# A change to a kernel

A Trainium2 kernel in raw Bass. Each change is traced through the code before it is run; then its result is given, and at the end why.

## The inputs

From the reference program:

~~~python
kernel_name = 'mk_gnn_ffn_d1_gnn_r8_ab3d14'
~~~

The reference program's inputs, by name, type and shape:

~~~text
x: float32 [12500, 256]
src: int32 [212500]
dst: int32 [212500]
L0_gnn_W: float32 [256, 256]
L0_gnn_att_src: float32 [4, 64]
L0_gnn_att_dst: float32 [4, 64]
L0_gnn_bias: float32 [256]
L0_gnn_ln_gamma: float32 [256]
L0_gnn_ln_beta: float32 [256]
L0_ffn_Wr: float32 [256, 8]
L0_ffn_br: float32 [8]
L0_ffn_W1: float32 [8, 256, 512]
L0_ffn_b1: float32 [8, 512]
L0_ffn_W2: float32 [8, 512, 256]
L0_ffn_b2: float32 [8, 256]
L0_ffn_gamma: float32 [256]
L0_ffn_beta: float32 [256]
~~~

## The kernel

This version passes the check below. Parts that the changes do not touch are left out, as marked.

~~~python
from contextlib import ExitStack
import math
import concourse.bass as bass
from concourse import mybir
F32 = mybir.dt.float32
BF16 = mybir.dt.bfloat16
I16 = mybir.dt.int16
I32 = mybir.dt.int32
U32 = mybir.dt.uint32
ALU = mybir.AluOpType
ACT = mybir.ActivationFunctionType
X = mybir.AxisListType.X
P = 128
TILES = 14
EARLY = 10
ACT_TILES = 4
# ... lines 17 to 24 left out
RING = 4
# ... lines 26 to 32 left out
GROUP = 512
# ... lines 34 to 43 left out
class At:
    def __init__(self, k, mul, off):
        self.k, self.mul, self.off = k, mul, off
    def number(self, lead=0):
        return self.k * self.mul + (self.off + lead)
    def slot(self, lead=0, ring=None):
        return (self.off + lead) % (ring or self.mul)
    def landed(self, dmas, lead=0, ring=None):
        ring = ring or self.mul
        return self.k * (16 * dmas * (self.mul // ring)) + 16 * dmas * ((self.off + lead) // ring + 1)
class Ticks:
    def __init__(self, sem, names, back):
        self.sem, self.names, self.back, self.at = sem, names.split(), back, 0
# ... lines 57 to 61 left out
    def value(self, name, at, lead=0):
        n = len(self.names)
        return at.k * (n * at.mul) + ((at.off + lead + self.back) * n + self.names.index(name) + 1)
    def wait(self, eng, name, at, lead=0):
        eng.wait_ge(self.sem, self.value(name, at, lead))
# ... lines 67 to 74 left out
        self.at = self.names.index(ahead[0]) if ahead else 0
# ... lines 76 to 82 left out
        self.at = n if then else 0
def build(nc, x, src_t, dst, W, att_src, att_dst, g_bias, g_gamma, g_beta, Wr, br, W1, b1, W2, b2,
          f_gamma, f_beta, out, N, E):
    D = x.shape[1]
    H, C = att_src.shape
    NE, _, F = W1.shape
    KD, KF = D // P, F // P
    chunks, STEPS, BLOCKS, GROUPS = sizes(N, E)
# ... lines 91 to 93 left out
    TW = AD + H
# ... lines 95 to 104 left out
    QB = GROUP // P
# ... lines 106 to 114 left out
    with ExitStack() as ctx:
        def sb(name, shape, dt=F32):
            return ctx.enter_context(nc.sbuf_tensor(name, shape, dt))
        def sem(name):
            return ctx.enter_context(nc.semaphore(name))
        bank = [ctx.enter_context(nc.psum_tensor(f"bank{i}", [P, 512], F32)) for i in range(8)]
# ... lines 121 to 129 left out
        ones = sb("ones", [P, P])
# ... lines 131 to 161 left out
        rows = sb("rows", [P, RING, TILES, TW])
# ... lines 163 to 209 left out
        wr_sb = sb("wr_sb", [P, KD, NE])
        rt = sb("rt", [1, 16, NE])
        top_i = sb("top_i", [1, NE], U32)
        top_ii = sb("top_ii", [1, NE], I32)
        wtop = sb("wtop", [P, 2])
        b1_sb = sb("b1_sb", [P, 2, KF])
        b2_sb = sb("b2_sb", [P, 2, D])
        b2_w = sb("b2_w", [P, D])
        fst = sb("fst", [P, QB, 6])
        fmv = sb("fmv", [P, QB, 2])
        ft = sb("ft", [P, QB])
        fv = sb("fv", [P, QB])
        fh = sb("fh", [P, QB])
        fq = sb("fq", [P, QB])
        flat_msg = msg[:, :, :, :].rearrange("p a t c -> p (a t c)")
        flat_rows = rows[:, :, :, :].rearrange("p a t c -> p (a t c)")
        flat_oh = oh[:, :, :, :].rearrange("p a t n -> p (a t n)")
        def part(flat, at, *shape):
            names = "abcd"[:len(shape)]
            assert at + math.prod(shape) <= flat.shape[1]
            return flat[:, at:at + math.prod(shape)].rearrange(
                f"p ({' '.join(names)}) -> p {' '.join(names)}", **dict(zip(names, shape)))
        n_in, n_row, n_xT = PAIR_RING * 2 * D, PAIR_RING * 2 * TW, 4 * KD * P
        x_in = part(flat_msg, 0, PAIR_RING, 2, D)
        row_out = part(flat_msg, n_in, PAIR_RING, 2, TW)
        xT = part(flat_msg, n_in + n_row, 2, 2, KD, P)
        w_att = part(flat_msg, n_in + n_row + n_xT, KD, 2, D)
        hT = part(flat_msg, 0, 2 * KF, GROUP)
        fxn = part(flat_msg, 2 * TILES * HC1 - 3 * QB * D, 3, QB, D)
        assert 2 * TILES * HC1 - 3 * QB * D >= max(TILES * HC1, 2 * KF * GROUP)
        slot_size, n_w = TILES * TW, 2 * KD * F
        EP = chunks * TILES
        wide = flat_rows[:, 0:EP].bitcast(I32)
        x_idx = flat_oh[:, 0:chunks * TILES].bitcast(I32)
        assert 2 * EP <= GATHERS * TW
        x_parts = [slice(i, min(i + X_BATCH, chunks)) for i in range(0, chunks, X_BATCH)]
        x_ring = X_SLOT * (RING - 1) // X_BATCH
        slot_parts = X_SLOT // X_BATCH
# ... lines 248 to 262 stand in the diff
        s_x = [sem(f"s_x{i}") for i in range(PAIR_RING)]
        s_tab = [sem(f"s_tab{i}") for i in range(PAIR_RING)]
        s_pad = sem("s_pad")
        s_sched = sem("s_sched")
        s_wide = sem("s_wide")
        s_narrow = sem("s_narrow")
# ... lines 269 to 272 left out
        s_win = [sem(f"s_win{i}") for i in range(RING)]
        s_xidx = sem("s_xidx")
        s_xrow = [sem(f"s_xrow{i}") for i in range(x_ring)]
        s_xsrc = [sem(f"s_xsrc{i}") for i in range(x_ring)]
        s_xrest = sem("s_xrest")
        s_xe = [sem(f"s_xe{i}") for i in range(2)]
# ... lines 279 to 285 stand in the diff
        s_stored = sem("s_stored")
        s_const = sem("s_const")
        s_pool = sem("s_pool")
        s_setup = sem("s_setup")
        s_once = sem("s_once")
        s_exp = sem("s_exp")
# ... lines 292 to 294 left out
        s_sp_held = sem("s_sp_held")
# ... lines 296 to 299 left out
        MSGS = [f"msg{i}" for i in range((TILES - ACT_TILES) // 2)]
        dve2 = Ticks(sem("dve2"), """
# ... lines 302 to 306 left out
        act2 = Ticks(sem("act2"), """oh_b* we we_act carry msgs0 ln2 y2 asrc^ msgs rexp acc carried nT oh* xrow xT wself selfm ln1 y1 xln xrstd""", 6)
        pe2 = Ticks(sem("pe2"), "nodemax* agg lT^ nT xrow xT lastT^ turned^ expand* carry half", 6)
        fin = At(0, 1, 0)
# ... lines 310 to 312 left out
        HID = [f"h{i}" for i in range(2 * KF)]
        def each(name, n=4):
            return " ".join(f"{name}_{i}" for i in range(n))
# ... lines 316 to 323 left out
        psX = [bank[i][:, :].rearrange("p (b k n) -> p b k n", b=2, k=KD) for i in (0, 1)]
        psH = [bank[i][:, 0:D + 2 * H] for i in (2, 3, 6, 7)]
        psW = bank[4][:, 0:D + 2 * H]
        psS = bank[5]
        psT, psR, psM = bank[0][0:SR, 0:P], bank[0][:, P:P + SR], bank[0][:, P + SR:P + 4 * SR]
        psO = [bank[i][:, :].bitcast(BF16)[:, 0:TILES // 2 * P] for i in (1, 2)]
        psE = bank[3][:, 0:3 * 2 * H * TILES]
        psA = bank[4][:, 0:HC1]
        psC = bank[5][0:1, 0:AW]
        psXT = [bank[5][:, 320:320 + P], bank[6][:, 328:328 + P]]
        psXR = bank[6][:, 64:64 + D + H]
        psV = bank[6][:, 0:TILES * H].rearrange("p (t h) -> p t h", h=H)
        psN = bank[7][:, 0:KD * (P + 1)].rearrange("p (k n) -> p k n", k=KD)
        psU = [bank[i][:, :] for i in range(PF)]
        psAl, psGa = [u[:, 0:HG] for u in psU], [u[:, HG:] for u in psU]
        psBe = [bank[i][:, :].rearrange("p (m n) -> p m n", m=2) for i in (4, 5)]
        psY = [bank[i][:, :].rearrange("p (q d) -> p q d", d=D) for i in (6, 7)]
        N_ATT = 3
        N_WX = N_ATT + 1
        N_LOWS = N_WX + 10
        N_DIAG = N_LOWS + 1 + 2 * 9 + 4
# ... lines 345 to 354 stand in the diff
        block = ctx.enter_context(nc.Block())
        def row(v):
            return v.rearrange("(a d) -> a d", a=1)
        def head_cols(ap):
            return ap.rearrange("p (h c) -> p h c", h=H)
        def over(ap, n):
            return ap.unsqueeze(len(ap.shape)).to_broadcast([*ap.shape, n])
        def hold(eng, counted, at=None):
            if at is None or not isinstance(at.k, int):
                eng.sem_inc(counted, 1)
        def four(k, step):
            for j in range(RING):
                step(At(k, RING, j + 1), -2, 5)
        def far_rounds(eng, total, step, long=False, left=0):
            end = left * RING + 3
            with eng.If(total > SURE * RING + 3):
                with eng.Fori(SURE - left, (STEPS - 3) // RING - left, WALK) as far:
                    with eng.If(far * RING + end < total):
                        with nc.Fori(far, far + WALK, engines=[eng.engine], hint_back_edge=long) as k:
# ... lines 374 to 376 left out
        def walk(eng, total, step, long=False, **final):
            early = eng.value_load(tot_i[0:1, 1:2], min_val=(SURE - 1) * RING + 3, max_val=STEPS - RING)
            for j in range(-4, 1):
                step(At(0, RING, j), -j, 5)
            for n in range(1, (SURE - 1) * RING + 1):
                step(At(0, RING, n), -2, 5)
            far_rounds(eng, total, step, long, left=1)
            for j in range(RING):
                step(At(early // RING, RING, j + 1), -2, 5, **(final if j == RING - 1 else {}))
        def among(lo, hi):
            return [lo <= lag <= hi for lag in (-2, -1, 0, 1, 2, 3, 4, 5)]
        def behind(total):
            return [At(total // RING, RING, j) for j in (1, 2, 3)]
        def each_pair(begin, end):
            return [At(p // PAIR_RING, PAIR_RING, p % PAIR_RING) for p in range(begin, end)]
        def pair_ahead(c):
            return (c - X_AHEAD) * PAIRS // chunks
        def stage(c):
            c = (c + x_turn * X_BATCH) % (x_ring * X_BATCH)
            return (c // X_SLOT + 1) * slot_size + c % X_SLOT * D
        def parts_of(slot):
            return [len(x_parts) - x_ring + (slot - 1) * slot_parts + j for j in range(slot_parts)]
        def x_rows_out(part):
            return (x_src.rearrange("(q i) d -> q (i d)", i=chunks)[:, part.start * D:part.stop * D],
                    flat_rows[:, bass.ds(stage(part.start), (part.stop - part.start) * D)])
# ... lines 402 to 411 left out
        def steps_to_run(eng):
            eng.wait_ge(s_setup, N_SETUP)
            return eng.value_load(tot_i[0:1, 0:1], min_val=SURE * RING + 3, max_val=STEPS)
        @block.sync
        def _(sp):
            sp.dma_start(wx[:, :, 0:D], W.rearrange("(k p) n -> p k n", p=P)).then_inc(s_w, 16)
            def load_pair(at, lead):
                sp.dma_start(x_in[:, at.slot(lead), :, :],
                             x[bass.ds(at.number(lead) * PAIR, PAIR), :].rearrange("(p b) d -> p b d", b=2))\
                  .then_inc(s_x[at.slot(lead)], 16)
            for b in range(3):
                load_pair(At(0, PAIR_RING, 0), b)
            sp.wait_ge(s_setup, 1)
# ... lines 425 to 427 left out
            for i, v in enumerate((g_bias, g_gamma, g_beta)):
                sp.dma_start(g_aff[:, i, :], row(v).to_broadcast([P, D])).then_inc(s_aff, 16)
            sp.dma_start(wr_sb[:, :, :], Wr.rearrange("(k p) e -> p k e", p=P)).then_inc(s_fwr, 16)
            sp.dma_start(rt[:, 0, :], row(br)).then_inc(s_fwr, 16)
            def store_pair(at, lead):
                p1_act.wait(sp, "lg1", at, lead)
                hold(sp, s_sp_held, at)
                sp.dma_start(table[bass.ds(at.number(lead) * PAIR, PAIR), :].rearrange("(p b) c -> p b c", b=2),
                             row_out[:, at.slot(lead), :, :]).then_inc(s_tab[at.slot(lead)], 16)
            def store_x(i):
                landed = sum(p.stop - p.start for p in x_parts[i % x_ring:i + 1:x_ring])
                sp.wait_ge(s_xrow[i % x_ring], 16 * landed)
                hold(sp, s_sp_held)
                sp.dma_start(*x_rows_out(x_parts[i])).then_inc(s_xsrc[i % x_ring], 16)
            def pair(at, more, stores=True):
                if more:
                    p1_pe.wait(sp, "T*", at, -2)
                    hold(sp, s_sp_held, at)
                    p1_dve.wait(sp, "stats*", at, -2)
                    hold(sp, s_sp_held, at)
# ... lines 448 to 464 left out
            def load_edges(at):
                slot = at.slot(1)
                c = entry(1, at, 5, chunks - 1)
                sp.dma_start(idx[slot][:, :], src_t[bass.ds(c * P, P), :]).then_inc(s_idx[slot], 16)
            def load_dst(slot, c):
                sp.dma_start(dst_s[:, slot, :], dst16.rearrange("(t o e) -> t o e", o=1, e=P)
                             [bass.ds(c * TILES, TILES), :, :].to_broadcast([TILES, R5, P])).then_inc(s_dst[slot], 16)
                sp.dma_start(dst_b[:, slot, :], dst16.rearrange("(a e) -> a e", e=CHUNK)
                             [bass.ds(c, 1), :].to_broadcast([P, CHUNK])).then_inc(s_dst[slot], 16)
            def load_window(at, lead):
                slot = at.slot(lead)
                w = entry(0, at, lead, N)
                sp.dma_start(tab_w[:, slot, :], table[bass.ds(w, P), :]).then_inc(s_win[slot], 16)
                sp.dma_start(x_w[:, slot, :], x[bass.ds(w, P), :]).then_inc(s_win[slot], 16)
            def store_xn(at, slot):
                w = entry(0, at, 0, N)
                sp.dma_start(xn_rows[bass.ds(w, P), :], xn[:, slot, :]).then_inc(s_xn, 16)
                sp.dma_start(xn_cols[:, :, bass.ds(w, P)].rearrange("k p n -> p k n"), xn_t[:, slot, :, :])\
                  .then_inc(s_xn, 16)
            def load_x(slot, c):
                sp.dma_start(xe[:, slot, :], x_src[bass.ds(c * P, P), :]).then_inc(s_xe[slot], 16)
            def step(at, lo, hi):
                before, prev, own, ahead, far, to_row, to_turn, to_load = among(lo, hi)
                if to_load:
                    dve2.wait(sp, "xstat", at, -1)
                    hold(sp, s_sp_held, at)
                    pe2.wait(sp, "xT", at, -1)
                    hold(sp, s_sp_held, at)
                    load_x(at.slot(5, 2), entry(1, at, 5, chunks - 1))
                if ahead:
                    sp.wait_ge(s_rows[at.slot(1)], rows_landed(at, 1))
                    hold(sp, s_sp_held, at)
                    load_edges(at)
                if far:
                    dve2.wait(sp, "ohT^", at)
                    hold(sp, s_sp_held, at)
                    load_dst(at.slot(0, 2), entry(1, at, 4, chunks - 1))
                if prev:
                    sp.wait_ge(s_mid, at.k * (16 * RING) + 16 * (at.off + 1))
                    hold(sp, s_sp_held, at)
                if prev:
                    dve2.wait(sp, "xmid", at)
                    hold(sp, s_sp_held, at)
                    w = entry(0, at, -1, N)
                    sp.dma_start(x_mid[bass.ds(w, P), :], x_o[:, at.slot(-1, 2), 0:D]).then_inc(s_mid, 16)
                    if ahead:
                        load_window(at, 3)
                if before:
                    sp.wait_ge(s_xn, at.k * (32 * RING) + 32 * (at.off + 1))
                    hold(sp, s_sp_held, at)
                    dve2.wait(sp, "xn", at)
                    hold(sp, s_sp_held, at)
                    act2.wait(sp, "nT", at)
                    hold(sp, s_sp_held, at)
                    store_xn(At(at.k, at.mul, at.off - 2), at.slot(0, 2))
# ... lines 520 to 527 left out
            hold(sp, s_sp_held)
# ... lines 529 to 531 left out
            for j in range(RING):
                pairs(IDX_AT[j], IDX_AT[j + 1])
                c = sp.value_load(step_tab[0:1, 1, TAB_LEAD + j:TAB_LEAD + j + 1], min_val=0, max_val=chunks - 1)
                sp.dma_start(idx[j][:, :], src_t[bass.ds(c * P, P), :]).then_inc(s_idx[j], 16)
# ... lines 536 to 539 left out
            for i, p in enumerate(x_parts):
# ... lines 541 to 543 left out
            hold(sp, s_sp_held)
            for j in range(2):
                load_dst(j, sp.value_load(step_tab[0:1, 1, TAB_LEAD + j:TAB_LEAD + j + 1], min_val=0, max_val=chunks - 1))
            x_left(sp, range(len(x_parts) - x_ring, len(x_parts)))
            load_x(0, sp.value_load(step_tab[0:1, 1, TAB_LEAD:TAB_LEAD + 1], min_val=0, max_val=chunks - 1))
# ... lines 549 to 551 left out
            def loop_step(at, lo, hi):
                step(at, lo, hi)
                if lo >= 1:
                    load_window(At(0, RING, 0), RING - lo)
                if lo == 1:
                    for i, v in enumerate((f_gamma, f_beta)):
# ... lines 558 to 561 left out
                    for r, n in col_pads:
                        sp.dma_start(xn_cols[:, :, r:r + n].rearrange("k p n -> p k n"),
                                     zeros[:, 0:n].unsqueeze(1).to_broadcast([P, KD, n])).then_inc(s_pad, 16)
                if lo == 0:
                    sp.wait_ge(s_pad, 16 * (2 * len(pads) + len(col_pads)))
                    hold(sp, s_sp_held, at)
            walk(sp, total, loop_step)
            ahead_of_last, last, over_last = behind(total)
            step(ahead_of_last, -2, 0)
            def load_rows(at, lead, to, rows_of):
                sp.dma_start(to[:, at.slot(lead), :, :],
                             rows_of[bass.ds(at.number(lead) * GROUP, GROUP), :].rearrange("(q p) d -> p q d", p=P))\
                  .then_inc(s_fx[at.slot(lead)], 16)
            def load_cols(at, lead):
                sp.dma_start(fxT[:, at.slot(lead), :, :],
                             xn_cols[:, :, bass.ds(at.number(lead) * GROUP, GROUP)].rearrange("k p n -> p k n"))\
                  .then_inc(s_fx[at.slot(lead)], 16)
            def load_group(at, lead):
                load_cols(at, lead)
                load_rows(at, lead, fxn, xn_rows)
                load_rows(at, lead, fx, x_mid)
            dve2.wait(sp, MSGS[-1], last, -2)
            hold(sp, s_sp_held)
            act2.wait(sp, "msgs", last, -2)
# ... lines 586 to 591 stand in the diff
            for g in range(2):
                load_cols(At(0, 3, 0), g)
                load_rows(At(0, 3, 0), g, fxn, xn_rows)
            step(over_last, -2, -1)
            fin_act.wait(sp, "nT", fin)
            hold(sp, s_sp_held)
            sp.wait_ge(s_xn, (total + 2) * 32)
            hold(sp, s_sp_held)
            store_xn(last, 0)
            for slot in range(RING):
                for sem_, n in ((s_idx, (total + (RING - 1 + RING - 1 - slot)) // RING * 16),
                                (s_win, (total + (1 + RING - 1 - slot)) // RING * 32)):
                    sp.wait_ge(sem_[slot], n)
                    hold(sp, s_sp_held)
            for slot in range(2):
                sp.wait_ge(s_dst[slot], (total + (1 + 2 - slot)) // 2 * 32)
                hold(sp, s_sp_held)
                sp.wait_ge(s_xe[slot], (total + (RING - slot)) // 2 * 16)
                hold(sp, s_sp_held)
# ... lines 611 to 620 stand in the diff
                sp.dma_start(w2_sb[:, i, :, :],
                             W2[bass.ds(e, 1), :, :].rearrange("o (k p) f -> p (o k) f", p=P)).then_inc(s_fw2, 16)
                sp.dma_start(b2_sb[:, i, :], b2[bass.ds(e, 1), :].to_broadcast([P, D])).then_inc(s_fw2, 16)
            sp.wait_ge(s_mid, (total + 2) * 16)
            hold(sp, s_sp_held)
            sp.wait_ge(s_xn, (total + 3) * 32)
            hold(sp, s_sp_held)
            sp3.credit(sp)
            with sp.Fori(0, (GROUPS - 1) // 6) as k:
                for j in range(6):
                    at3, at2 = At(k * 2, 3, j), At(k * 3, 2, j)
                    dve3.wait(sp, "out", at2, -1)
                    hold(sp, s_sp_held)
                    load_group(at3, 2)
                    dve3.wait(sp, "out", at2)
                    hold(sp, s_sp_held)
                    sp.dma_start(out[bass.ds(at2.number() * GROUP, GROUP), :].rearrange("(q p) d -> p q d", p=P),
                                 fo[:, at2.slot(), :, :]).then_inc(s_stored, 16)
                    sp.wait_ge(s_stored, at2.k * 32 + 16 * (j + 1))
                    hold(sp, s_sp_held)
                    sp3.skip(sp, ["stored"], at2)
            last = At(0, 2, GROUPS - 1)
            dve3.wait(sp, "out", last)
            hold(sp, s_sp_held)
            tail = [(r, min(P, N - r)) for r in range((GROUPS - 1) * GROUP, N, P)]
            for q, (r, n) in enumerate(tail):
                sp.dma_start(out[r:r + n, :], fo[0:n, last.slot(), q, :]).then_inc(s_stored, 16)
            sp.wait_ge(s_stored, 16 * (GROUPS - 1 + len(tail)))
            for j in range(3):
                sp.wait_ge(s_fx[j], 48 * len([g for g in range(GROUPS + 1) if g % 3 == j]))
        @block.gpsimd
        def _(pool):
            pool.iota(iota_col[:, :], [[0, 1]], base=0, channel_multiplier=1,
                      allow_small_or_imprecise_dtypes=True).then_inc(s_const, 1)
            pool.memset(ones[:, :], 1.0).then_inc(s_const, 1)
# ... lines 656 to 662 left out
            def gather_x(c):
# ... lines 664 to 669 left out
                pool.indirect_dma_start(flat_rows[:, bass.ds(stage(c), D)], None, x,
                                        bass.IndirectOffsetOnAxis(ap=x_idx[:, c * TILES + GATHERS:(c + 1) * TILES], axis=0),
# ... lines 672 to 682 left out
            def gather(at, lo, hi, repeated=False, cell=0, tiles=GATHERS):
# ... lines 684 to 691 left out
                if not first_row:
                    act2.wait(pool, "msgs", at, -3)
                    hold(pool, s_granted, at)
                    dve2.wait(pool, MSGS[-1], at, -3)
# ... lines 696 to 703 left out
                for t in range(GATHERS):
# ... lines 705 to 709 left out
                    if t < tiles:
                        n = LAST_ROWS if tiles < GATHERS and t == tiles - 1 else P
                        pool.indirect_dma_start(rows[0:n, slot, t, :], None, table,
                                                bass.IndirectOffsetOnAxis(ap=idx[slot][0:n, t:t + 1], axis=0),
                                                bounds_check=None, oob_is_err=False).then_inc(s_rows[slot], 16)
            for n in range(-4, SURE * RING + 1):
                gather(At(0, RING, n), -n if n < 1 else -2, 5)
# ... lines 717 to 720 left out
            pool.wait_ge(s_once, 4)
            for g in range(GROUPS - 1):
                at, at3 = At(0, 2, g), At(0, 3, g)
                b11, b21 = [fxT[:, at3.slot(), k, 0:HG] for k in range(KD)]
                b12, b22 = [fxT[:, at3.slot(), k, HG:] for k in range(KD)]
                pool.wait_ge(s_fx[at3.slot()], at3.landed(3))
# ... lines 727 to 734 left out
        def _(pe):
# ... lines 736 to 750 left out
            pe.wait_ge(s_setup, N_ATT)
            for k in range(KD):
                mm = pe.matmul(psW[:, D:], ones[:, :], wx[:, k, D:], start=(k == 0), stop=(k == KD - 1))
            mm.then_inc(s_once, 1)
            pe.wait_ge(s_setup, N_WX)
# ... lines 756 to 771 left out
            pe.wait_ge(s_setup, N_LOWS)
            pe.matmul(psS[:, 0:256], ones[0:1, :], lows[0:1, 1, :], start=True, stop=True)
            pe.matmul(psS[:, 256:512], ones[0:1, :], lows[0:1, 2, :], start=True, stop=True).then_inc(s_once, 1)
            pairs(SCHED_AT[0], SCHED_AT[1])
            pe.wait_ge(s_setup, N_DIAG)
# ... lines 777 to 780 left out
            mm.then_inc(s_once, 1)
# ... lines 782 to 789 left out
            def step(at, lo, hi, late=True, before_carry=0):
                s, q = at.slot(0, 2), at.slot(-1, 2)
                before, prev, own, ahead, far, to_row, to_turn, to_load = among(lo, hi)
                def sums(tiles, of, lead):
                    for t in tiles:
                        if t == TILES - ACT_TILES:
                            act2.wait(pe, "msgs0", at, lead)
                        elif t == TILES - ACT_TILES // 2:
                            act2.wait(pe, "msgs", at, lead)
                        elif t % 2 == 0 and t // 2 < len(MSGS):
                            dve2.wait(pe, MSGS[t // 2], at, lead)
                        mm = pe.matmul(psA, oh[:, of, t, :], msg[:, of, t, :], start=(t == 0), stop=(t == TILES - 1))
                    return mm
                if ahead:
                    dve2.wait(pe, "LAST_LO*", at)
# ... lines 805 to 824 left out
                if before:
                    dve2.wait(pe, "xn", at)
                    dve2.wait(pe, "zsum", at, -1)
# ... lines 828 to 833 left out
                if to_row:
                    dve2.wait(pe, MSGS[-1], at)
# ... lines 836 to 841 left out
                if to_turn:
                    pe.wait_ge(s_xe[at.slot(4, 2)], at.landed(1, 4, 2))
                    dve2.wait(pe, MSGS[-1], at)
# ... lines 845 to 851 left out
                if far:
                    dve2.wait(pe, "LASTMAX^", at)
                    pe2.mark("lastT^", pe.matmul(psR, lastmax[:, :], ident[0:SR, 0:SR], start=True, stop=True))
                    dve2.wait(pe, "ohT^", at)
# ... lines 856 to 862 left out
                if ahead:
                    dve2.wait(pe, "LO*", at)
# ... lines 865 to 873 left out
                if prev:
                    dve2.wait(pe, "merged3", at)
# ... lines 876 to 880 left out
                if own:
                    act2.wait(pe, "acc", at)
                    pe2.mark("half", sums(range(before_carry, EARLY), s, 0))
                else:
                    pe2.skip(pe, ["half"], at)
            walk(pe, total, step)
            ahead_of_last, last, over_last = behind(total)
            step(ahead_of_last, -2, 1)
# ... lines 889 to 895 stand in the diff
                    return w1_sb[:, e, k, (2 * h + i) * P:(2 * h + i + 1) * P]
                def combo(c, m):
                    e, h = divmod(m, KF // 2)
# ... lines 899 to 905 stand in the diff
                    if m % 2:
                        pe3.mark(f"P2_{m // 2}", mm)
                pool3.wait(pe, "T4", at)
                pe.wait_ge(s_setup, N_COMBOS)
                for m in range(PF):
                    act3.wait(pe, f"p1_{m}", at)
                    pe3.mark(f"P5_{m}", pe.matmul(psGa[m], combo(0, m), fx_c[:, 0, :], start=False, stop=True,
                                                  skip_group_check=True))
                for m in range(PF):
                    act3.wait(pe, f"p5_{m}", at)
                    pe3.mark(f"P6_{m}", pe.matmul(psAl[m], combo(1, m), fx_c[:, 1, :], start=False, stop=True,
                                                  skip_group_check=True))
                for m in range(PF):
                    act3.wait(pe, f"u2_{m}", at)
                    pe3.mark(f"P7_{m}", pe.matmul(psAl[m], combo(2, m), fx_c[:, 2, :], start=False, stop=True,
                                                  skip_group_check=True))
                for m in range(PF):
                    dve4.wait(pe, f"c22_{m}", at)
                    pe3.mark(f"P4_{m}", pe.matmul(psAl[m], block_of(1, 1, m), fx_c[:, 3, :], start=False, stop=True,
                                                  skip_group_check=True))
                for m in range(PF):
# ... lines 927 to 932 stand in the diff
                    for f in range(2 * KF):
                        e, fk = divmod(f, KF)
                        if q == QB // 2 and f % 2 == 0:
                            act3.wait(pe, f"c12_{f // 2}", at)
                        mm = pe.matmul(psY[q // 2][:, q % 2, :], hT[:, f, q * P:(q + 1) * P], w2_sb[:, e, fk, :],
                                       start=(f == 0), stop=(f == 2 * KF - 1))
                pe3.mark("out", mm)
            def last_group(at, at3):
                n = QL * P
                pe.wait_ge(s_fx[at3.slot()], at3.landed(3))
                for f in range(2 * KF):
                    e, fk = divmod(f, KF)
# ... lines 945 to 947 left out
                    for k in range(KD):
                        mm = pe.matmul(psU[f % len(psU)][:, 0:n], w1_sb[:, e, k, fk * P:(fk + 1) * P],
                                       fxT[:, at3.slot(), k, 0:n], start=(k == 0), stop=(k == KD - 1))
                    fin_pe3.mark(HID[f], mm)
                dve3.wait(pe, "res", at, -1)
                for q in range(QL):
                    for f in range(2 * KF):
                        e, fk = divmod(f, KF)
                        if q == 0:
                            fin_act3.wait(pe, HID[f], fin)
                        mm = pe.matmul(psY[q // 2][:, q % 2, :], hT[:, f, q * P:(q + 1) * P], w2_sb[:, e, fk, :],
                                       start=(f == 0), stop=(f == 2 * KF - 1))
                fin_pe3.mark("out", mm)
            fin_dve.wait(pe, "xn", fin)
            dve2.wait(pe, "zsum", over_last)
            for k in range(KD):
                mm = pe.matmul(psN[:, k, :], xn[:, 0, k * P:(k + 1) * P], turn_by[:, 2, :], start=True, stop=True)
            mm.then_inc(s_once, 1)
            pe.wait_ge(s_setup, N_MEAN)
            pe.wait_ge(s_fwr, 64)
# ... lines 968 to 977 stand in the diff
        @block.scalar
        def _(act):
            x_lists = src_t[0:chunks * P, :].rearrange("(q i) t -> q (i t)", i=chunks)
            act.dma_start(x_idx[:, 0:X_FIRST * TILES], x_lists[:, 0:X_FIRST * TILES]).then_inc(s_xidx, 16)
            for i, v in enumerate((att_src, att_dst)):
# ... lines 983 to 1010 left out
            pair_rstd(At(0, PAIR_RING, 0), 0)
# ... lines 1012 to 1017 left out
            def step(at, lo, hi, late=True, missing=0):
                s, q = at.slot(0, 2), at.slot(-1, 2)
                before, prev, own, ahead, far, to_row, to_turn, to_load = among(lo, hi)
                def copy_one_hots(to):
                    half = TILES // 2
                    for i in range(2):
                        ins = act.activation(to[:, i * half:(i + 1) * half, :],
# ... lines 1025 to 1040 left out
                if own:
                    dve2.wait(act, "DMIN", at)
# ... lines 1043 to 1056 left out
                if before:
                    dve2.wait(act, "mv_m", at)
# ... lines 1059 to 1075 left out
                if prev:
                    dve2.wait(act, "r_d", at)
                    act2.mark("rexp", act.activation(r_f[:, :], r_d[:, :], ACT.Exp))
                    pe2.wait(act, "agg", at)
                    dve2.wait(act, "biased3", at, -1)
# ... lines 1081 to 1116 left out
                if own:
                    dve2.wait(act, "self_d", at)
# ... lines 1119 to 1127 left out
                if prev:
                    dve2.wait(act, "mv", at)
# ... lines 1130 to 1134 left out
                if to_turn:
                    dve2.wait(act, "xvar", at)
# ... lines 1137 to 1142 left out
            ahead_of_last, last, over_last = behind(total)
# ... lines 1144 to 1150 left out
            act.wait_ge(s_setup, N_MEAN)
# ... lines 1152 to 1154 left out
            for n in N_EXP:
                act.wait_ge(s_setup, n)
                act.activation(rt[:, 13, :], rt[:, 14, :], ACT.Exp).then_inc(s_exp, 1)
            act3.credit(act)
            def group(at):
                def bias(i, m):
                    e, h = divmod(m, KF // 2)
                    return b1_sb[:, e, 2 * h + i:2 * h + i + 1]
                for m in range(PF):
                    pe3.wait(act, f"P1_{m}", at)
                    act3.mark(f"p1_{m}", act.activation(hT[:, 2 * m, 0:HG], psAl[m], ACT.Copy))
                for m in range(PF):
                    pe3.wait(act, f"P5_{m}", at)
                    act3.mark(f"p5_{m}", act.activation(hT[:, 2 * m + 1, HG:], psGa[m], ACT.Copy))
                for m in range(PF):
                    pe3.wait(act, f"P6_{m}", at)
                    act3.mark(f"u2_{m}", act.activation(hT[:, 2 * m, HG:], psAl[m], ACT.Copy))
                for m in range(PF):
                    if m % 2 == 0:
                        dve4.wait(act, f"c11_{m // 2}", at)
                    act3.mark(f"c11_{m}", act.activation(hT[:, 2 * m, 0:HG], hT[:, 2 * m, 0:HG], ACT.Gelu, bias=bias(0, m)))
                for m in range(PF):
                    pe3.wait(act, f"P4_{m}", at)
                    act3.mark(f"c21_{m}", act.activation(hT[:, 2 * m + 1, 0:HG], psAl[m], ACT.Gelu, bias=bias(1, m)))
                for m in range(PF):
                    dve4.wait(act, f"c22_{m}", at)
                    act3.mark(f"c22_{m}", act.activation(hT[:, 2 * m + 1, HG:], hT[:, 2 * m + 1, HG:], ACT.Gelu, bias=bias(1, m)))
                for m in range(PF):
                    dve4.wait(act, f"c12_{m}", at)
                    act3.mark(f"c12_{m}", act.activation(hT[:, 2 * m, HG:], hT[:, 2 * m, HG:], ACT.Gelu, bias=bias(0, m)))
# ... lines 1185 to 1196 left out
        def _(dve):
            done = [0]
            def link(ins):
                done[0] += 1
                ins.then_inc(s_setup, 1)
                dve.wait_ge(s_setup, done[0])
# ... lines 1203 to 1238 left out
            dve.wait_ge(s_once, 1)
# ... lines 1240 to 1266 left out
            dve.wait_ge(s_once, 2)
# ... lines 1268 to 1300 left out
            dve.wait_ge(s_once, 3)
# ... lines 1302 to 1313 left out
            def step(at, lo, hi):
# ... lines 1315 to 1322 left out
                def done(name):
                    if name not in left_out:
                        dve2.wait(dve, name, at)
# ... lines 1326 to 1362 left out
                pr, part = psR.rearrange("p (t r) -> p t r", r=R5), [last_p[:, :, i, :] for i in range(3)]
# ... lines 1364 to 1382 left out
                mark(own, "D", lambda: dve.tensor_tensor(le[:, :, :], ze[:, :, :], edge_v[:, :, H:], ALU.subtract))
# ... lines 1384 to 1530 left out
            ahead_of_last, last, over_last = behind(total)
# ... lines 1532 to 1560 left out
            def halves(at):
# ... lines 1562 to 1566 left out
                for m in range(PF):
                    pe3.wait(dve, f"P7_{m}", at)
                    dve4.mark(f"c22_{m}", dve.tensor_tensor(hT[:, 2 * m + 1, HG:], psAl[m], hT[:, 2 * m + 1, HG:], ALU.add))
                for m in range(PF):
                    pe3.wait(dve, f"P3_{m}", at)
                    dve4.mark(f"c12_{m}", dve.tensor_tensor(hT[:, 2 * m, HG:], psGa[m], hT[:, 2 * m, HG:], ALU.add))
            def summed(at, at3, n_q, out):
                y = fo[:, at.slot(), 0:n_q, :]
                out()
                sp3.wait(dve, "stored", at, -2)
                for i in range(0, n_q, 2):
                    n = min(2, n_q - i)
                    ins = dve.tensor_tensor(y[:, i:i + n, :], psY[i // 2][:, 0:n, :], fxn[:, at3.slot(), i:i + n, :], ALU.add)
                dve3.mark("res", ins)
            def finished(at, at3, n_q):
                y = fo[:, at.slot(), 0:n_q, :]
# ... lines 1583 to 1585 left out
                dve3.mark("b2", dve.tensor_tensor(y, y, b2_w[:, :].unsqueeze(1).to_broadcast([P, n_q, D]), ALU.add))
# ... lines 1587 to 1589 left out
                for q in range(n_q):
                    ins = dve.scalar_tensor_tensor(out=y[:, q, :], in0=y[:, q, :], scalar=fmv[:, q, 0:1],
                                                   in1=f_aff[:, 0, :], op0=ALU.subtract, op1=ALU.mult)
# ... lines 1593 to 1599 left out
                dve3.mark("out", dve.tensor_tensor(y, y, fx[:, at3.slot(), 0:n_q, :], ALU.add))
# ... lines 1601 to 1603 left out
            dve2.wait(dve, "xmid", over_last)
# ... lines 1605 to 1611 left out
            fin_dve.mark("xn", dve.tensor_scalar(xn[:, 0, :], x_o[:, 0, 0:D], x_o[:, 0, D:D + 1], ln2[:, 3:4],
                                                 ALU.subtract, ALU.mult))
            dve.wait_ge(s_once, 4)
            link(dve.tensor_tensor(zcol[:, :], zcol[:, :], psN[:, :, P], ALU.add))
            assert done[0] == N_MEAN
            dve.wait_ge(s_once, 5)
            link(dve.scalar_tensor_tensor(out=rt[:, 1, :], in0=bank[4][0:1, 0:NE], scalar=1.0 / N, in1=rt[:, 0, :],
                                          op0=ALU.mult, op1=ALU.add))
            exps = [0]
            def softmax(src, to):
                link(dve.tensor_reduce(rt[:, 15, 0:1], rt[:, src, :], X, ALU.max))
                link(dve.tensor_scalar(rt[:, 14, :], rt[:, src, :], rt[:, 15, 0:1], None, ALU.subtract))
                assert done[0] == N_EXP[exps[0]]
                exps[0] += 1
                dve.wait_ge(s_exp, exps[0])
                link(dve.tensor_reduce(rt[:, 15, 1:2], rt[:, 13, :], X, ALU.add))
                link(dve.reciprocal(rt[:, 15, 2:3], rt[:, 15, 1:2]))
                link(dve.tensor_scalar(rt[:, to, :], rt[:, 13, :], rt[:, 15, 2:3], None, ALU.mult))
            softmax(1, 2)
            capacity = float(math.ceil(N * CAPACITY_FACTOR / NE))
            link(dve.tensor_scalar(rt[:, 3, :], rt[:, 2, :], float(N), 1e-30, ALU.mult, ALU.max))
            link(dve.reciprocal(rt[:, 4, :], rt[:, 3, :]))
            link(dve.tensor_scalar(rt[:, 5, :], rt[:, 4, :], capacity, 1.0, ALU.mult, ALU.min))
            link(dve.tensor_tensor(rt[:, 6, :], rt[:, 5, :], rt[:, 2, :], ALU.mult))
            link(dve.max(rt[:, 8, :], rt[:, 6, :]))
# ... lines 1637 to 1642 stand in the diff
            assert done[0] == N_EXP[exps[0]]
            dve.wait_ge(s_exp, exps[0] + 1)
            link(dve.tensor_reduce(rt[:, 15, 1:2], rt[:, 13, 0:2], X, ALU.add))
            link(dve.reciprocal(rt[:, 15, 2:3], rt[:, 15, 1:2]))
# ... lines 1647 to 1663 stand in the diff
                link(dve.tensor_scalar(flat, flat, wtop[:, i:i + 1], None, ALU.mult))
            link(dve.tensor_scalar(b2_w[:, :], b2_sb[:, 0, :], wtop[:, 0:1], None, ALU.mult))
            link(dve.scalar_tensor_tensor(out=b2_w[:, :], in0=b2_sb[:, 1, :], scalar=wtop[:, 1:2], in1=b2_w[:, :],
                                          op0=ALU.mult, op1=ALU.add))
            assert done[0] == N_EXPERT
            def groups(g, n_q=QB):
                return At(0, 2, g), At(0, 3, g), n_q
            for g in range(GROUPS - 1):
                at = At(0, 2, g)
# ... lines 1673 to 1677 left out
            whole, short = groups(GROUPS - 2), groups(GROUPS - 1, QL)
# ... lines 1679 to 1682 left out
def kernel(**inputs):
# ... lines 1684 to 1686 left out
    N, E = inputs["x"].shape[0], inputs["src"].shape[0]
    chunks, _, blocks, _ = sizes(N, E)
    padded = chunks * CHUNK
    host = {k: _np.ascontiguousarray(v) for k, v in inputs.items()}
    rows = _np.zeros(((blocks + ROWS_RING - 1) * P, host["x"].shape[1]), host["x"].dtype)
# ... lines 1692 to 1699 left out
    arrays.update((k, host[k]) for k in _WEIGHTS)
# ... lines 1701 to 1711 left out
~~~

## The check

Each version is built for the chip and then run in the instruction-level simulator with its race detector on. The run must end, and the outputs must be finite and agree with the reference within bounds. A version can fail by a data race, a semaphore race, a deadlock, NaN or inf, wrong values, a read of memory that it has not written, or a refusal by the build. The simulator fills memory that was never written with NaN and refuses most reads of bytes that still belong to an earlier tile.

## Change 1, to the kernel above

~~~diff
--- before.py
+++ after.py
@@ -248,15 +248,17 @@
         x_turn = -len(x_parts) % x_ring
         narrow = flat_rows[:, EP:2 * EP].bitcast(I16)[:, 0:EP]
         fx = part(flat_rows, 0, 3, QB, D)
-        w1_sb = part(flat_rows, slot_size, 2, KD, F)
-        w2_sb = part(flat_rows, slot_size + n_w, 2, KF, D)
-        fo = part(flat_rows, slot_size + 2 * n_w, 2, QB, D)
-        fxT = part(flat_rows, 3 * slot_size, 3, KD, GROUP)
+        n_all = NE * KD * F
+        w1_all = part(flat_rows, 3 * QB * D, NE, KD, F)
+        fxT = part(flat_rows, RING * slot_size - 3 * KD * GROUP, 3, KD, GROUP)
+        w1_sb = sb("w1_sb", [P, 2, KD, F])
+        w2_sb = sb("w2_sb", [P, 2, KF, D])
+        fo = sb("fo", [P, 2, QB, D])
         HG, PF = GROUP // 2, KF
         assert KD == 2 and KF % 2 == 0 and PF == 4
         w1_c = part(flat_oh, 0, 4, 2, KF // 2, P)
         fx_c = part(flat_oh, 4 * KF * P, 4, HG)
-        assert 3 * QB * D <= slot_size and slot_size + 2 * n_w + 2 * QB * D <= 3 * slot_size
+        assert 3 * QB * D + n_all <= RING * slot_size - 3 * KD * GROUP
         s_w = sem("s_w")
         s_att = sem("s_att")
         s_aff = sem("s_aff")
@@ -279,7 +281,7 @@
         s_mid = sem("s_mid")
         s_xn = sem("s_xn")
         s_fwr = sem("s_fwr")
-        s_fw1 = [[sem(f"s_fw1_{i}_{half}") for half in range(2)] for i in range(2)]
+        s_fw1 = sem("s_fw1")
         s_fb1 = sem("s_fb1")
         s_fw2 = sem("s_fw2")
         s_fx = [sem(f"s_fx{i}") for i in range(3)]
@@ -345,10 +347,11 @@
         N_SETUP = N_DIAG + 2
         N_MEAN = N_SETUP + 2 + 1
         N_PICKED = N_MEAN + 13
-        N_EXP = [N_MEAN + 3, N_PICKED + 2, N_PICKED + 7]
+        N_CHOSEN = [N_PICKED + 1, N_PICKED + 2]
+        N_COMBOS = N_PICKED + 6
+        N_EXP = [N_MEAN + 3, N_COMBOS + 2, N_COMBOS + 7]
         N_TOP = N_EXP[2] + 3
-        N_COMBOS = N_TOP + 5
-        N_EXPERT = N_COMBOS + 4
+        N_EXPERT = N_TOP + 5
         WTOP = 9
         pads = [(r, min(P, XO_ROWS - r)) for r in range(N, XO_ROWS, P)]
         col_pads = [(r, min(D, XO_ROWS - r)) for r in range(N, XO_ROWS, D)]
@@ -586,6 +589,8 @@
             hold(sp, s_sp_held)
             for g in range(2):
                 load_rows(At(0, 3, 0), g, fx, x_mid)
+            sp.dma_start(w1_all.rearrange("p e k f -> p (e k) f"),
+                         W1.rearrange("e (k p) f -> p (e k) f", p=P)).then_inc(s_fw1, 16)
             step(last, -2, 0)
             pe2.wait(sp, "agg", last)
             hold(sp, s_sp_held)
@@ -611,10 +616,6 @@
             sp.wait_ge(s_setup, N_PICKED)
             picked = [sp.value_load(top_ii[0:1, i:i + 1], min_val=0, max_val=NE - 1) for i in range(2)]
             for i, e in enumerate(picked):
-                for half in range(2):
-                    f = slice(half * F // 2, (half + 1) * F // 2)
-                    sp.dma_start(w1_sb[:, i, :, f], W1[bass.ds(e, 1), :, f].rearrange("o (k p) f -> p (o k) f", p=P))\
-                      .then_inc(s_fw1[i][half], 16)
                 sp.dma_start(b1_sb[:, i, :], b1[bass.ds(e, 1), :].rearrange("o (k p) -> p (o k)", p=P),
                              allow_slow_non_contiguous=True).then_inc(s_fb1, 16)
             for i, e in enumerate(picked):
@@ -889,7 +890,7 @@
             step(last, -2, 0, before_carry=EARLY // 2)
             step(over_last, -2, -1, late=LAST_LATE)
             pe3.credit(pe)
-            def group(at, at3):
+            def group(at, at3, between=None):
                 x0, x1 = [fxT[:, at3.slot(), k, 0:HG] for k in range(KD)], [fxT[:, at3.slot(), k, HG:] for k in range(KD)]
                 def block_of(i, k, m):
                     e, h = divmod(m, KF // 2)
@@ -899,7 +900,7 @@
                     return w1_c[:, c, e, h, :]
                 pe.wait_ge(s_fx[at3.slot()], at3.landed(3))
                 for m in range(PF):
-                    pe.wait_ge(s_fw1[m // 2][m % 2], 16)
+                    pe.wait_ge(s_setup, N_CHOSEN[m // (PF // 2)])
                     pe3.mark(f"P1_{m}", pe.matmul(psAl[m], block_of(0, 0, m), x0[0], start=True, stop=True))
                 for m in range(PF):
                     mm = pe.matmul(psBe[m // 2][:, m % 2, :], block_of(0, 1, m), x0[1], start=True, stop=True)
@@ -927,6 +928,8 @@
                     act3.wait(pe, f"c21_{m}", at)
                     pe3.mark(f"P3_{m}", pe.matmul(psGa[m], combo(3, m), x1[1], start=False, stop=True,
                                                   skip_group_check=True))
+                if between:
+                    between()
                 dve3.wait(pe, "res", at, -1)
                 pe.wait_ge(s_setup, N_EXPERT)
                 for q in range(QB):
@@ -968,10 +971,12 @@
             for k in range(KD):
                 mm = pe.matmul(bank[4][0:1, 0:NE], zcol[:, k:k + 1], wr_sb[:, k, :], start=(k == 0), stop=(k == KD - 1))
             mm.then_inc(s_once, 1)
-            pe.wait_ge(s_setup, N_TOP)
-            pe.matmul(bank[5][:, 0:2], ones[0:1, :], rt[0:1, WTOP, 0:2], start=True, stop=True).then_inc(s_once, 1)
-            pe.wait_ge(s_setup, N_TOP + 1)
-            with pe.Fori(0, (GROUPS - 1) // 6) as k:
+            def weights_out():
+                pe.wait_ge(s_setup, N_TOP)
+                pe.matmul(psY[1][:, 0, 0:2], ones[0:1, :], rt[0:1, WTOP, 0:2], start=True, stop=True).then_inc(s_once, 1)
+            for j in range(6):
+                group(At(0, 2, j), At(0, 3, j), weights_out if j == 0 else None)
+            with pe.Fori(1, (GROUPS - 1) // 6) as k:
                 for j in range(6):
                     group(At(k * 3, 2, j), At(k * 2, 3, j))
             last_group(At(0, 2, GROUPS - 1), At(0, 3, GROUPS - 1))
@@ -1637,6 +1642,18 @@
             link(dve.max_index(top_i[:, :], rt[:, 8, :], rt[:, 6, :]))
             link(dve.tensor_copy(top_ii[:, :], top_i[:, :]))
             assert done[0] == N_PICKED
+            picked = [dve.value_load(top_ii[0:1, i:i + 1], min_val=0, max_val=NE - 1) for i in range(2)]
+            dve.wait_ge(s_fw1, 16)
+            for i, e in enumerate(picked):
+                link(dve.tensor_copy(w1_sb[:, i, :, :].unsqueeze(1), w1_all[:, bass.ds(e, 1), :, :]))
+                assert done[0] == N_CHOSEN[i]
+            a11, a12, a21, a22 = [w1_sb[:, :, k, :].rearrange("p e (h i f) -> p e h i f", i=2, f=P)[:, :, :, i, :]
+                                  for i in range(2) for k in range(KD)]
+            link(dve.tensor_tensor(w1_c[:, 0, :, :, :], a21, a22, ALU.add))
+            link(dve.tensor_tensor(w1_c[:, 1, :, :, :], w1_c[:, 0, :, :, :], a11, ALU.subtract))
+            link(dve.tensor_tensor(w1_c[:, 2, :, :, :], a11, a21, ALU.subtract))
+            link(dve.tensor_tensor(w1_c[:, 3, :, :, :], a12, w1_c[:, 1, :, :, :], ALU.subtract))
+            assert done[0] == N_COMBOS
             softmax(6, 7)
             link(dve.max(rt[:, 8, :], rt[:, 7, :]))
             link(dve.tensor_scalar(rt[:, 14, :], rt[:, 8, :], rt[:, 8, 0:1], None, ALU.subtract))
@@ -1647,17 +1664,7 @@
             link(dve.tensor_scalar(rt[:, WTOP, 0:2], rt[:, 13, 0:2], rt[:, 15, 2:3], None, ALU.mult))
             assert done[0] == N_TOP
             dve.wait_ge(s_once, 6)
-            link(dve.tensor_copy(wtop[:, :], bank[5][:, 0:2]))
-            for e in range(2):
-                for half in range(2):
-                    dve.wait_ge(s_fw1[e][half], 16)
-            a11, a12, a21, a22 = [w1_sb[:, :, k, :].rearrange("p e (h i f) -> p e h i f", i=2, f=P)[:, :, :, i, :]
-                                  for i in range(2) for k in range(KD)]
-            link(dve.tensor_tensor(w1_c[:, 0, :, :, :], a21, a22, ALU.add))
-            link(dve.tensor_tensor(w1_c[:, 1, :, :, :], w1_c[:, 0, :, :, :], a11, ALU.subtract))
-            link(dve.tensor_tensor(w1_c[:, 2, :, :, :], a11, a21, ALU.subtract))
-            link(dve.tensor_tensor(w1_c[:, 3, :, :, :], a12, w1_c[:, 1, :, :, :], ALU.subtract))
-            assert done[0] == N_COMBOS
+            link(dve.tensor_copy(wtop[:, :], psY[1][:, 0, 0:2]))
             dve.wait_ge(s_fw2, 64)
             for i in range(2):
                 flat = w2_sb[:, i, :, :].rearrange("p k d -> p (k d)")
~~~

### Trace

1. The hunks, in order.
 - Layout: `w1_all` is placed in `flat_rows` from `3 * QB * D`. `fxT` moves to the end of `flat_rows`. `w1_sb`, `w2_sb` and `fo` become separate SBUF tensors. An assert is replaced.
 - `s_fw1` becomes one semaphore.
 - The `s_setup` constants are renumbered, `N_COMBOS` among them, with a new `N_CHOSEN`.
 - Sync queue: one DMA of all of `W1` into `w1_all` is added before `step(last, -2, 0)`.
 - Sync queue: the per-expert W1 loads are removed.
 - PE `group`: a `between` argument is added, P1 waits on `N_CHOSEN`, and `between()` stands after the P3 loop.
 - PE tail: `weights_out` writes `psY[1]` (bank 7). Six groups are unrolled, then `Fori(1, ...)`.
 - DVE: two copies from `w1_all` and the four combos move ahead of the softmax.
 - DVE: `wtop` is read from `psY[1]`, and the old combo block goes.

2. Sizes. `assert KD == 2 and KF % 2 == 0 and PF == 4` gives D = 256 and F = 512, and `QB` = `GROUP // P` = 4. So `fx` is 3·4·256 = 3072 words and `fxT` is 3·2·512 = 3072 words. `dve.max(rt[:, 8, :], ...)` with NE columns suggests NE = 8, so `n_all` is 8192 and `w1_all` is words 3072 to 11264. `TW = AD + H` is not fully printed. The old assert says 3072 fits in one slot, and 14·264 = 3696 per slot is plausible. Then slot 1 starts at about 3696, slot 2 at about 7392 and slot 3 at about 11088. The table row holds at least D = 256 features, so a slot is at least 3584 words, and `w1_all` reaches into slots 1 and 2 for any such width. The new assert compares only sizes, not the lifetime of ring slots.

3. Which rows are live when the new DMA is issued? `behind(total)` returns offsets 1, 2, 3. The queue waits `sp.wait_ge(s_xn, (total + 2) * 32)` one step beyond `over_last`. The earlier form is `32 * (number + 1)`, so total is 4k+3 and `last` is chunk 4k+2, in slot 2. The DMA stands after `dve2.wait(sp, MSGS[-1], last, -2)` and `act2.wait(sp, "msgs", last, -2)`. Those name step 4k, which frees slot 0. The gather side agrees: it waits `"msgs", at, -3`, and the row lead used by `rows_landed(at, 1)` is 1, so chunk c+4 replaces chunk c after messages of c.

4. Does another earlier wait on the Sync queue cover chunks 4k+1 and 4k+2? `step(ahead_of_last, -2, 0)` waits `xmid`, `xn` and `nT` at step 4k+1. None of these is a mark of step 4k+2. The messages of chunk 4k+2 belong to step `last`: PE's own sums wait `dve2.wait(pe, MSGS[t // 2], at, lead)` with lead 0. The first Sync wait that covers them is `pe2.wait(sp, "agg", last)`, two statements after the new DMA. So the write of `w1_all` over slot 2 is unordered with the DVE message reads of that slot. The bodies of those reads are left out, but a wait kept for slot reuse (`MSGS[-1]`) says who reads.

5. Could the issuing order save it? The gathers come from the gpsimd queue and the load from the sync queue. The Trainium skill's DMA page says nothing orders DMAs except a wait on the completion semaphore. The only wait on `s_fw1` is DVE's, after `N_PICKED`, which guards the consumer and not the overwritten rows. The old code loaded W1 after `N_PICKED`, which lies behind all message steps; that protection left with the removed block. The race stands.

6. `s_setup` counts. After `N_PICKED` there are two copies (+1, +2) and four combos (+6 = `N_COMBOS`). The softmax adds two before its exponent (`N_COMBOS + 2`), then three, then max and subtract (+7). Three more reach `N_TOP`; `wtop`, two w2 scalings and two b2 links give +5 = `N_EXPERT`. All counts agree.

7. The DVE copy of `w1_all[:, bass.ds(e, 1), :, :]` against `w1_sb[:, i].unsqueeze(1)` has shapes [128, 1, 2, 512] on both sides, in SBUF. It waits 16 on `s_fw1`, which receives one DMA increment of 16. `rearrange("e (k p) f -> p (e k) f")` matches the destination order. No fault here.

8. Bank 7. `weights_out` writes two columns of `psY[1]` for DVE. `psN` in that bank was read before `N_TOP`. The output matmuls follow `N_EXPERT`, which follows the copy to `wtop`. This closes as a bank question.

9. Can group 0 reach `between()`? It is after the P3 loop. P4 waits `dve4.wait(pe, f"c22_{m}", at)`, and P3 waits `c21`, which ScalarE makes from P4. `c22` is marked by DVE in `halves`, whose calls come in the group loop after `assert done[0] == N_EXPERT`; the printed DVE lines from `N_PICKED` to there hold no call of it. Before that DVE stands at `dve.wait_ge(s_once, 6)`, and the sixth increment is that of `weights_out`. PE waits for DVE and DVE for PE: on the printed lines this is a cycle, in group 0.

10. Loop indices. Six unrolled groups and `Fori(1, ...)` with `At(k * 3, 2, j)` and `At(k * 2, 3, j)` continue at k = 1 with group 6. They agree.

11. Two faults are left. The cycle of step 9 would stop the run in the first FFN group. The overwrite of steps 3 to 5 comes earlier in time, at the end of the graph pass, and is unordered on every schedule, so the race detector should meet it before the engines stop. The forecast is a data race on the rows ring, with the hang as the next candidate.

Verdict before the run: it fails with a data race (chance of passing: 3 in 100).

### Result

The version failed with a data race.

~~~text
RaceCondition: Single-core race (core 0)
WRITE(rows) without proper synchronization with prior op READ(rows) which is DVE instruction #8335, but this WRITE is only synchronized with DVE instructions through #8332. The current op is SDMA packets on HWDGE queue of SP (qSPDynamicHW) engines 0,1,2,3,4,5,6,7,8,9,10,11,12,13,14,15 (#1249 on engine 0).
Prior Instruction I-59651 : DVE TensorTensor wait:S[dve2]>=R[DVE_tmp_59648] out=[dt.float32@ze_set:[[56, 128], [1, 56]]] in=[dt.float32@rows_set+7793:[[15064, 128], [269, 14], [1, 4]], dt.float32@edge_v_set:[[112, 128], [8, 14], [1, 4]]] op=AluOpType.add  update:S[dve2]++1
Current Instruction I-9671 :  SP DMACopy out=[dt.float32@rows_set+3072:[[15064, 128], [512, 16], [1, 512]]] in=[dt.float32@in_L0_ffn_W1_set:[[512, 128], [65536, 16], [1, 512]]] queue=qSPDynamicHW mode=Copy oob_is_err=True cce_op=AluOpType.bypass single_packet=False ant_dge_precooked=True  update:S[s_fw1]+=16
~~~

## Trying a fix

Step 3 found it: `TW` is 269, slot 2 starts at word 7532, and DVE #8335 reads it from 7793 inside the SP write from 3072. Only #8332 was covered. `over_last` waits cover all DVE and ScalarE reads. Step 9's cycle needs `between()` before P4.

~~~diff
--- before.py
+++ after.py
@@ -590,6 +590,4 @@
             for g in range(2):
                 load_rows(At(0, 3, 0), g, fx, x_mid)
-            sp.dma_start(w1_all.rearrange("p e k f -> p (e k) f"),
-                         W1.rearrange("e (k p) f -> p (e k) f", p=P)).then_inc(s_fw1, 16)
             step(last, -2, 0)
             pe2.wait(sp, "agg", last)
@@ -599,4 +597,6 @@
                 load_rows(At(0, 3, 0), g, fxn, xn_rows)
             step(over_last, -2, -1)
+            sp.dma_start(w1_all.rearrange("p e k f -> p (e k) f"),
+                         W1.rearrange("e (k p) f -> p (e k) f", p=P)).then_inc(s_fw1, 16)
             fin_act.wait(sp, "nT", fin)
             hold(sp, s_sp_held)
@@ -921,4 +921,6 @@
                     pe3.mark(f"P7_{m}", pe.matmul(psAl[m], combo(2, m), fx_c[:, 2, :], start=False, stop=True,
                                                   skip_group_check=True))
+                if between:
+                    between()
                 for m in range(PF):
                     dve4.wait(pe, f"c22_{m}", at)
@@ -929,6 +931,4 @@
                     pe3.mark(f"P3_{m}", pe.matmul(psGa[m], combo(3, m), x1[1], start=False, stop=True,
                                                   skip_group_check=True))
-                if between:
-                    between()
                 dve3.wait(pe, "res", at, -1)
                 pe.wait_ge(s_setup, N_EXPERT)
~~~

The SP waits for `xmid` and `nT` at `over_last` are above every `dve2` and `act2` count of `last`, so all row readers are done, and no wait or hold is added. P1 to P7 need no DVE `halves`, so `weights_out` now runs before DVE has to supply `c22`. Bank 7 stays free until the output matmuls. The `s_setup` counts stay as they were. The remaining risk is an ordering in left-out lines, such as a reader of the one-hots behind the earlier combos. Chance of passing: 76 in 100.

The patched version passed the check.

The pass confirms the two moves together; neither was tested alone, and the patched version was not run on a chip. It cures both faults, adding no wait. The W1 load gives up its overlap with the Sync queue's last two steps. That all ring readers count before those waits rests on left-out lines. "P1 to P7 need no DVE `halves`" is false: P4 waits for `c22`, and P3 for `c21`, made from P4.

## Why change 1 failed

The rule that decides the race is in the message: a write needs a synchronisation with the earlier read. The Trainium skill's overview says that engines meet only through semaphores, so on a chip W1 could replace rows not yet read: real harm, dependent on timing (not run). Before the change the W1 loads stood behind `sp.wait_ge(s_setup, N_PICKED)`.

The cycle has its own rule: an engine must give what its partner waits for before it waits for that partner's later work. Before the change, PE issued the `rt[0:1, WTOP, 0:2]` matmul ahead of its first group.

The trace in hindsight. Steps 3 and 4 decided it: the message waits name step 4k and those of `step(ahead_of_last, -2, 0)` name step 4k+1, while slot 2 is still read.

Step 2 is false in "3696 per slot is plausible": a slot is 14·269 = 3766, so slots 1, 2 and 3 start at 3766, 7532 and 11298, not "about 3696", "about 7392" and "about 11088". The overlap with slots 1 and 2 stands, though not "for any such width": slot 2 is reached only while a slot is shorter than 5632 words.

In step 4, the claim that `"agg", last` covers those reads is false: in the list of `pe2`, `agg` stands before `half`, and `half` of step 4k+2 closes the sums of the first tiles of chunk 4k+2, so `agg` of that step can close only the sums of chunk 4k+1. It expected message reads; the reported one is the score add.

The result settles the row width and the DVE race; it does not name the gather or ScalarE. Step 9's cycle follows from the printed lines (not run); the patched version lacks it, since `between()` now stands before the P4 loop.

To carry over. When a load is moved earlier into a buffer that aliases a ring, compute which slots its words cover and find, on the issuing queue, a wait that covers, directly or through other engines, the last use of each such slot; an assert on sizes says nothing of lifetimes.
